# A change to a kernel

A Trainium2 kernel in raw Bass. Each change is traced through the code before it is run; then its result is given, and at the end why.

## The inputs

From the reference program:

~~~python
kernel_name = 'mk_xattn_ffn_d1_seqx_r2_4f4bd9'
~~~

The reference program's inputs, by name, type and shape:

~~~text
x: float32 [8, 512, 2048]
ctx_4096: float32 [8, 512, 2048]
L0_ffn_A_w: float32 [512, 2048]
L0_ffn_B_w: float32 [2048, 512]
L0_ffn_Wq_w: float32 [16, 2048]
L0_ffn_keys: float32 [64, 16]
~~~

## The kernel

This version passes the check below. Parts that the changes do not touch are left out, as marked.

~~~python
from contextlib import ExitStack
import numpy as np
import concourse.bass as bass
from concourse import mybir
F32 = mybir.dt.float32
F32R = mybir.dt.float32r
ALU = mybir.AluOpType
ACT = mybir.ActivationFunctionType
B, L, D = 8, 512, 2048
P = 128
CH = 512
GPB = D // CH
# ... lines 13 to 18 left out
NFFN, EXPERTS, RANK, RDIM, TOPE = 512, 64, 8, 16, 16
# ... lines 20 to 22 left out
KD = D // P
KN = NFFN // P
# ... lines 25 to 28 left out
def transform_tables():
# ... lines 30 to 64 left out
    for par in range(2):
        for fn in (cos, sin):
            for half in range(2):
# ... lines 68 to 75 left out
                elif half == 0:
# ... lines 77 to 104 left out
def build_program(nc, x, ctx, a_w, b_w, wq_w, keys, tables, out):
    with ExitStack() as st:
        place = [st]
        def sb(name, shape, dt=F32):
            return place[0].enter_context(nc.sbuf_tensor(name, shape, dt))
# ... lines 110 to 114 left out
        def sem(name):
            return st.enter_context(nc.semaphore(name))
        ident, pace = sb("ident", [P, P]), sb("pace", [P, 32])
        bn_x, norm_x = sb("bn_x", [P, LT, GPB, 6]), [sb(f"norm_x{n}", [P, LT, 2]) for n in range(2)]
        rstd2, shift2 = sb("rstd2", [P, TT]), sb("shift2", [P, TT])
        early = ExitStack()
        place[0] = early
        xfs, v_cyc, v_neg = [None, None], [None, None], [None, None]
        xfs[0], half_fold, stat_in = sb("xf0", [P, 4, CH]), sb("half_fold", [P, 4, CH]), sb("stat_in", [P, LT, CH])
        xfs[1], vf = sb("xf1", [P, 4, CH]), sb("vf", [P, 4, CH])
        fwd, v_last = sb("fwd", [P, 13, P]), sb("v_last", [P, CH])
        v_cyc[0], v_neg[0] = sb("v_cyc0", [P, 6, CH]), sb("v_neg0", [P, 6, CH])
        p_f, lags = sb("p_f", [P, 4, CH]), sb("lags", [P, 2, L])
        e, pick = sb("e", [P, CT, L]), sb("pick", [P, CT, L])
        v_neg[1], v_cyc[1] = sb("v_neg1", [P, 6, CH]), sb("v_cyc1", [P, 6, CH])
        w_hi, w_lo = sb("w_hi", [P, LT, CH], F32R), sb("w_lo", [P, LT, CH], F32R)
        wts_hi, wts_lo = sb("wts_hi", [P, 16, P], F32R), sb("wts_lo", [P, 16, P], F32R)
        prod = sb("prod", [P, 2, 4, CH])
        r_f, back = sb("r_f", [P, 8, CH]), sb("back", [P, 12, P])
        att_sb = sb("att_sb", [P, 4, CH])
        ones, rstd, shift = sb("ones", [P, 2]), sb("rstd", [P, LT]), sb("shift", [P, LT])
        consts = sb("consts", [P, 1 + LT])
        top, exp_top = sb("top", [P, CT, 16]), sb("exp_top", [P, CT, TOPK])
        neg_max, exp_sum, inv_sum = sb("neg_max", [P, CT]), sb("exp_sum", [P, CT]), sb("inv_sum", [P, CT])
        evac_ps = [ps(f"evac{s}", [P, CH]) for s in range(2)]
        lag_ps = [ps(f"lag{s}", [P, L]) for s in range(2)]
        pair_ps = ps("pair", [P, 4, CH])
        early.close()
        place[0] = st
        rows = [sb(f"rows{n}", [P, D]) for n in range(2)]
        xin, cin = sb("xin", [P, D // 2]), sb("cin", [P, D // 2])
# ... lines 146 to 153 stand in the diff
        score_exp, gate = sb("score_exp", [P, EXPERTS]), sb("gate", [P, EXPERTS])
        zg = sb("zg", [P, NFFN])
        zt_hi, zt_lo = sb("zt_hi", [P, KN, P], F32R), sb("zt_lo", [P, KN, P], F32R)
        b_in = under("b_in", [P, 4, KN, 512])
        b_lo, b_hi = sb("b_lo", [P, 4, KN, 512], F32R), sb("b_hi", [P, 4, KN, 512], F32R)
        tp_ps = [ps(f"tp{n}", [P, 4, P]) for n in range(2)]
        z_ps, sc_ps, zt_ps = ps("z", [P, NFFN]), ps("score_sums", [P, 512]), ps("zt", [P, KN, P])
        out_ps = [ps(f"out{n}", [P, 512]) for n in range(2)]
        start_loaded, tables_loaded, fwd_loaded, tables_split = (
            sem("start_loaded"), sem("tables_loaded"), sem("fwd_loaded"), sem("tables_split"))
        stat_loaded, stat_used = sem("stat_loaded"), sem("stat_used")
        norm_step, root_done, norm_ready = sem("norm_step"), sem("root_done"), sem("norm_ready")
        consts_set = sem("consts_set")
        x_loaded = [sem(f"x_loaded{n}") for n in range(2)]
        v_loaded, last_loaded, normed = sem("v_loaded"), sem("last_loaded"), sem("normed")
        x_half, x_ready, v_half, v_ready = sem("x_half"), sem("x_ready"), sem("v_half"), sem("v_ready")
        evac_ready, evac_act, evac_dve, minus_done = sem("evac_ready"), sem("evac_act"), sem("evac_dve"), sem("minus_done")
        dc_ready, dc_put = sem("dc_ready"), sem("dc_put")
        w_hi_done, w_lo_done = sem("w_hi_done"), sem("w_lo_done")
        pair_ready, prod_ready, add_done = sem("pair_ready"), sem("prod_ready"), sem("add_done")
        lag_ready, odd_copied, corr_summed = sem("lag_ready"), sem("odd_copied"), sem("corr_summed")
        topk_step, exp_done, inv_done, picked = sem("topk_step"), sem("exp_done"), sem("inv_done"), sem("picked")
        weighted, w_folded = sem("weighted"), sem("w_folded")
        even_copied, att_done, stored = sem("even_copied"), sem("att_done"), sem("stored")
        rows_loaded = [[sem(f"rows_loaded{n}_{h}") for h in range(2)] for n in range(RING)]
        small_loaded, xin_loaded, out_stored = sem("small_loaded"), sem("xin_loaded"), sem("out_stored")
        cin_loaded, c_added = sem("cin_loaded"), sem("c_added")
        part_loaded = [sem(f"part_loaded{n}") for n in range(PARTS)]
# ... lines 182 to 188 stand in the diff
        z_ready, zg_ready, zt_ready, zt_hi_done, zt_lo_done = (
            sem("z_ready"), sem("zg_ready"), sem("zt_ready"), sem("zt_hi_done"), sem("zt_lo_done"))
        out_ready, out_taken = sem("out_ready"), sem("out_taken")
        x_t = x.rearrange("b (j p) d -> b p j d", p=P)
        ctx_t = ctx.rearrange("b (j p) d -> b p j d", p=P)
        att_t = out.rearrange("b (j p) d -> b p j d", p=P)
        x_halves = x.rearrange("b l d -> (b l) d").rearrange("(h p) d -> h p d", p=P // 2)
        out_quarters, out_eighths = (out.rearrange("b l d -> (b l) d").rearrange("(h p) d -> h p d", p=P // n) for n in (4, 8))
        out_halves = out.rearrange("b l d -> (b l) d").rearrange("(h p) d -> h p d", p=P // 2)
        def at_tile(arr, t, pieces=2):
            return arr[bass.ds(pieces * t, pieces)].rearrange("h p d -> (h p) d")
        def quarter(r, off):
            return (3 + r + off) % GPB, (3 + r + off) // GPB
        def at_group(arr, k, r, off):
            q, later = quarter(r, off)
            return arr[bass.ds(k + later, 1), :, :, q * CH:(q + 1) * CH].rearrange("o p j c -> (o p) j c")
        def turned(l):
            return (evac_ps[0][:], pair_ps[:, 2, :], pair_ps[:, 3, :], evac_ps[1][:])[l]
        def left_in(t):
            return evac_ps[t][:] if t < 2 else lag_ps[t - 2][:]
        def is_step(i, n):
            return isinstance(i, int) and i == n
        def evac_cyc(i, n):
            return n if is_step(i, 0) else 12 * i - 4 + n
        def evac_neg(i, n):
            return 4 + n if is_step(i, 0) else 12 * i + n
        def evac_wt(i, n):
            return 12 * i + 4 + n - (8 if is_step(i, GROUPS) else 0)
# ... lines 217 to 220 left out
        def pair_out(i, n):
            return 8 * i + n - (2 if is_step(i, GROUPS) else 0)
        def prod_x(i, n):
            return n if is_step(i, 0) else 6 * i - 4 + n
        def prod_w(i, n):
            return 6 * i - 2 + n - (2 if is_step(i, GROUPS) else 0)
# ... lines 227 to 244 left out
        HALVES = (slice(0, D // 2), slice(D // 2, D))
# ... lines 246 to 249 left out
        def tp_at(t, q):
            return 4 * t + q
        def out_at(t, q):
            return 4 * t + q
        def later_tile(u):
            return not (isinstance(u, int) and u + 2 >= TT)
# ... lines 256 to 267 left out
        def _(sp):
# ... lines 269 to 292 left out
            def body(k, r, a, b, f, s):
                i = 4 * k + 3 + r
                if i + 2 < GROUPS:
                    sp.wait_ge(pair_ready, pair_x(i, 1) + 1)
# ... lines 297 to 332 left out
            def last_group(i):
                sp.wait_ge(stored, 16 * GPB)
                sp.wait_ge(pair_ready, pair_x(i - 1, 1) + 1)
                sp.wait_ge(stat_used, LT * (1 + GPB * (B - 1)))
                for h in range(2):
                    load_rows(0, 0, h)
                load_others(0, 0, 0)
                sp.wait_ge(v_ready, i + 1)
                for h in range(2):
                    load_rows(0, 1, h)
                sp.wait_ge(pair_ready, pair_x(i, 1) + 1)
                load_part(0)
                sp.wait_ge(evac_ready, evac_neg(i, 3) + 1)
                sp.wait_ge(dc_ready, i + 1)
                load_part(1)
                load_part(2)
                load_others(0, 0, 1)
                sp.wait_ge(prod_ready, prod_w(i, 3) + 1)
                sp.wait_ge(dc_put, i)
                load_part(3)
                load_others(0, 1, 0)
            def last_step(i):
                sp.wait_ge(evac_ready, evac_wt(i, 3) + 1)
                for h in range(2):
                    load_rows(0, 2, h)
                load_others(0, 1, 1)
                sp.wait_ge(prod_ready, prod_w(i, 1) + 1)
                for h in range(2):
                    load_rows(0, 3, h)
                sp.wait_ge(pair_ready, pair_w(i, 3) + 1)
# ... lines 363 to 371 stand in the diff
            def tile_step(u, k, r, a, b, f):
                if later_tile(u) and not (isinstance(u, int) and u < 2):
                    sp.wait_ge(out_stored, 16 * (2 * u - 2))
                    load_rows(k, 3 + r, 1)
                if later_tile(u):
                    load_others(k, 3 + r, 1)
                if later_tile(u + 1):
                    load_others(k, 4 + r, 0)
                if is_step(u, 1):
                    sp.wait_ge(stored, 16 * GROUPS)
                if b:
                    store_half(u, r, 0)
                    if later_tile(u + 1):
                        sp.wait_ge(out_stored, 16 * (2 * u - 1))
                        load_rows(k, 4 + r, 0)
                    store_half(u, r, 1)
            each_tile(sp, tile_step)
            sp.wait_ge(out_stored, 2 * 16 * TT)
        @block.tensor
        def _(pe):
            def split_mm(out, lhs_hi, lhs_lo, rhs_hi, rhs_lo, start, stop):
                nc.tensor.matmul(out, lhs_hi, rhs_hi, start=start, stop=False)
                nc.tensor.matmul(out, lhs_hi, rhs_lo, start=False, stop=False)
                return nc.tensor.matmul(out, lhs_lo, rhs_hi, start=False, stop=stop)
            def turn_tile(t, q):
                if q == 0:
# ... lines 398 to 407 stand in the diff
                def ctx_cyclic():
                    pe.wait_ge(v_ready, i + 1)
                    for n, fold in enumerate((0, 3, 2, 1)):
                        if n < 2:
                            if not is_step(i, 0):
                                pe.wait_ge(picked, CT * (i - 1) + n + 1)
                        else:
                            pe.wait_ge(evac_act, 6 * i + n - 1)
                        nc.tensor.matmul(evac_ps[n % 2][:], fwd[:, n, :], vf[:, fold, :], start=True, stop=True).then_inc(evac_ready, 1)
                def x_spectrum(n):
                    if n == 0:
                        pe.wait_ge(x_ready, i + 1)
                    if is_step(i, 1):
                        pe.wait_ge(prod_ready, prod_x(0, n) + 1)
                    elif not is_step(i, 0):
                        if n == 0:
                            pe.wait_ge(even_copied, i - 1)
                        else:
                            pe.wait_ge(att_done, i - 1)
                    for part, (t, fold) in enumerate(((4, 0), (1, 3)) if n == 0 else ((2, 2), (3, 1))):
                        last = nc.tensor.matmul(pair_ps[:, 2 * n + part, :], fwd[:, t, :], xfs[i % 2][:, fold, :], start=True, stop=True)
                    last.then_inc(pair_ready, 1)
                def ctx_negacyclic():
                    for n in range(4):
                        if n < 3:
                            pe.wait_ge(evac_act, 6 * i + 3 + n)
                        else:
                            pe.wait_ge(evac_dve, 2 * i + 1)
# ... lines 436 to 439 left out
                def turn_weights():
# ... lines 441 to 443 left out
                    for l in range(LT):
                        if l == 0 and a:
                            pe.wait_ge(evac_act, 6 * i + 6)
                        elif l == 1 and a:
                            pe.wait_ge(prod_ready, prod_x(i, 1) + 1)
                        elif l == 1:
                            pe.wait_ge(att_done, i - 1)
                        elif l == 3 and a:
                            pe.wait_ge(evac_dve, 2 * i + 2)
                        for t in range(CT):
                            last = nc.tensor.transpose(turned(l)[:, t * P:(t + 1) * P], pick[:, t, l * P:(l + 1) * P], ident[:])
                        last.then_inc(evac_ready, 1)
                def corr(tiles):
                    if is_step(i, 0):
                        pe.wait_ge(tables_loaded, 16 * 5)
                    pe.wait_ge(add_done, prod_x(i, 1) + 1)
                    for t in tiles:
                        if t >= 2:
                            pe.wait_ge(corr_summed, corr_at(i, t - 2, 1))
                        elif not is_step(i, 0):
                            pe.wait_ge(picked, CT * (i - 1) + 3 + t)
                        ch = slice(t * P, (t + 1) * P)
                        for part, cols in enumerate((slice(0, L // 2), slice(L // 2, L))):
                            for par in range(2):
                                last = nc.tensor.matmul(lag_ps[t % 2][:, cols], p_f[:, 2 * par + part, ch], lags[:, par, cols],
                                                        start=par == 0, stop=par == 1)
                        last.then_inc(lag_ready, 1)
                def weights_spectrum(n):
                    blk = W_BLOCKS[n]
                    if n >= 2:
                        pe.wait_ge(prod_ready, prod_w(i, n - 2) + 1)
                    elif a:
                        pe.wait_ge(prod_ready, prod_x(i, n) + 1)
                    elif n == 0:
# ... lines 478 to 483 left out
                    for part, first in sorted(enumerate((cos_in, sin_in)), key=lambda pf: pf[1]):
                        if n == 0:
                            pe.wait_ge(w_lo_done, LT * (i - 1) + first + 2)
                        for h in range(2):
                            t = 4 * blk + 2 * part + h
                            last = split_mm(pair_ps[:, 2 * (n % 2) + part, :], wts_hi[:, t, :], wts_lo[:, t, :],
                                            w_hi[:, first + h, :], w_lo[:, first + h, :], h == 0, h == 1)
                    last.then_inc(pair_ready, 1)
                def out_row(bank, n):
                    row = ((5, 7, 0), (4, 6, 1), (5, 7, 2), (4, 6, 3))[bank][n]
                    return nc.tensor.matmul(pair_ps[:, bank, :], back[:, 3 * bank + n, :], r_f[:, row, :], start=n == 0, stop=n == 2)
                if a:
                    ctx_cyclic()
                    x_spectrum(0)
                    x_spectrum(1)
                    ctx_negacyclic()
                if b:
                    turn_weights()
                if a:
                    corr((0, 1))
                if b:
                    for n in range(4):
                        weights_spectrum(n)
                if is_step(i, GROUPS):
                    turn_tile(0, 0)
                    turn_tile(0, 1)
                if a:
                    corr((2, 3))
                if b:
                    pe.wait_ge(prod_ready, prod_w(i, 2) + 1)
                    pe.wait_ge(add_done, prod_w(i, 1) + 1)
                    for bank in (0, 1):
                        out_row(bank, 0)
                        out_row(bank, 1)
                    pe.wait_ge(prod_ready, prod_w(i, 3) + 1)
                    for bank in (2, 3):
                        out_row(bank, 0)
# ... lines 521 to 550 stand in the diff
                    pe.wait_ge(zg_ready, u)
                    for m in range(KN):
# ... lines 553 to 566 stand in the diff
                def out_bank(q):
                    if is_step(u, 1) and q == 0:
                        pe.wait_ge(part_hi, PARTS)
                        pe.wait_ge(part_lo, PARTS)
                    if not (is_step(u, 1) and q < 2):
                        pe.wait_ge(out_taken, out_at(u - 1, q) - 1)
                    for m in range(KN):
                        last = split_mm(out_ps[q % 2][:], zt_hi[:, m, :], zt_lo[:, m, :],
                                        b_hi[:, q, m, :], b_lo[:, q, m, :], m == 0, m == KN - 1)
                    last.then_inc(out_ready, 1)
                if f:
                    turn_tile(u + 1, 0)
                    turn_tile(u + 1, 1)
                if b:
                    pe.wait_ge(zt_hi_done, u)
                    pe.wait_ge(zt_lo_done, u)
# ... lines 583 to 592 stand in the diff
            each_tile(pe, tile_step)
        @block.vector
        def _(dve):
            held = [0]
            def hold(sem_, value):
                dve.wait_ge(sem_, value)
                nc.vector.memset(pace[:, held[0] % 32:held[0] % 32 + 1], 0.0)
                held[0] += 1
            def statistics(src, q, n, tiles=range(LT)):
                for j in tiles:
                    op = nc.vector.bn_stats(bn_x[:, j, q, :], src[:, j, :])
                    if n is not None:
                        op.then_inc(stat_used, 1)
            def means(m):
                if not is_step(m, 0):
                    hold(norm_ready, NORM_OPS * m)
                for j in range(LT):
                    nc.vector.bn_aggr(norm_x[0][:, j, :], bn_x[:, j, :, :].rearrange("p g s -> p (g s)")).then_inc(norm_step, 1)
            def invert(m):
                dve.wait_ge(root_done, 3 * m + 3)
                nc.vector.reciprocal(norm_x[1][:, :, 1], norm_x[1][:, :, 1]).then_inc(norm_step, 1)
            dve.wait_ge(start_loaded, 16 * GPB)
            for q, buf in enumerate((e[:], pick[:], p_f[:], r_f[:, 4:8, :])):
                statistics(buf, q, None)
            nc.vector.memset(pace[:], 0.0).then_inc(stat_used, LT)
            hold(stat_used, LT)
            means(0)
            invert(0)
            mean2, root2, near2 = norm_x[0][:, 0, :], norm_x[1][:, 0, 0:1], norm_x[1][:, 0, 1:2]
            bn_x2 = bn_x[:, 0, :, :]
            def part_low(n):
                dve.wait_ge(part_hi, n + 1)
                nc.vector.tensor_tensor(part_of(n, a_lo, b_lo), part_of(n, a_in, b_in), part_of(n, a_hi, b_hi).bitcast(F32),
                                        ALU.subtract).then_inc(part_lo, 1)
# ... lines 627 to 633 stand in the diff
                for q in (2 * h, 2 * h + 1):
                    nc.vector.bn_stats(bn_x2[:, q, :], rows[slot][:, q * 512:(q + 1) * 512]).then_inc(stat2_step, 1)
            def tile_mean(t):
                hold(stat2_step, 9 * t + 4)
                nc.vector.bn_aggr(mean2, bn_x2.rearrange("p g s -> p (g s)")).then_inc(stat2_step, 1)
                dve.wait_ge(stat2_step, 9 * t + 5)
                nc.vector.tensor_scalar(root2, mean2[:, 1:2], EPS, None, ALU.add).then_inc(stat2_step, 1)
            def tile_normalizer(t):
                col = bass.ds(t, 1)
                dve.wait_ge(root2_done, t + 1)
                nc.vector.reciprocal(near2, near2).then_inc(stat2_step, 1)
                dve.wait_ge(stat2_step, 9 * t + 7)
                nc.vector.tensor_tensor(root2, root2, near2, ALU.mult).then_inc(stat2_step, 1)
                dve.wait_ge(stat2_step, 9 * t + 8)
                nc.vector.scalar_tensor_tensor(root2, root2, -0.5, near2, ALU.mult, ALU.mult).then_inc(stat2_step, 1)
                dve.wait_ge(stat2_step, 9 * t + 9)
                nc.vector.scalar_tensor_tensor(rstd2[:, col], root2, 1.5, near2, ALU.add, ALU.mult).then_inc(norm2_ready, 1)
                dve.wait_ge(norm2_ready, 2 * t + 1)
                nc.vector.scalar_tensor_tensor(shift2[:, col], mean2[:, 0:1], -1.0, rstd2[:, col],
                                               ALU.mult, ALU.mult).then_inc(norm2_ready, 1)
            def body(k, r, a, b, f, s):
                i = 4 * k + 3 + r
                cur, before = (r + 1) % 2, r % 2
                def products(idx, pair, vs, plus_one):
                    c_ps, s_ps = (pair_ps[:, 2 * pair + part, :].unsqueeze(1).broadcast_to((P, 2, CH)) for part in range(2))
                    slot = prod[:, pair, :, :]
                    if not (isinstance(idx, int) and idx < 2):
                        dve.wait_ge(add_done, idx - 1)
# ... lines 662 to 685 left out
                def topk(t, stage):
# ... lines 687 to 689 left out
                    elif stage == 1:
                        dve.wait_ge(topk_step, topk_at(i, t, 0))
                        op = nc.vector.tensor_scalar(neg_max[:, t:t + 1], top[:, t, 0:1], -1.0, None, ALU.mult)
                    elif stage == 2:
                        op = nc.vector.match_replace(pick[:, t, :], top[:, t, 0:8], e[:, t, :], NEG)
                    elif stage == 3:
                        hold(topk_step, topk_at(i, t, 2))
                        op = nc.vector.max(top[:, t, 8:16], pick[:, t, :])
                    elif stage == 4:
# ... lines 699 to 724 left out
                if a:
                    for n in range(2):
                        dve.wait_ge(pair_ready, pair_x(i, n) + 1)
# ... lines 728 to 763 left out
                if b:
                    for n in range(4):
                        blk = W_BLOCKS[n]
                        dve.wait_ge(pair_ready, pair_w(i, n) + 1)
# ... lines 768 to 773 left out
                        products(prod_w(i, n), n % 2, vs, blk < 2)
# ... lines 775 to 780 left out
                    tile_low(0, 1)
                    part_low(0)
                    tile_low(0, 2)
                    tile_low(0, 3)
                    part_low(1)
                    part_low(2)
                if a:
                    topk_stages((0, 1), range(6))
                    for t in (0, 1):
                        choose(t)
                    sums_of((2, 3))
                    topk_stages((2, 3), range(4))
                if is_step(i, GROUPS - 1):
                    choose_last()
                if b:
                    dve.wait_ge(even_copied, i)
                    dve.wait_ge(pair_ready, pair_out(i, 1) + 1)
                    nc.vector.tensor_tensor(att_sb[:, 0:2, :], att_sb[:, 2:4, :], pair_ps[:, 2:4, :], ALU.add)
                    nc.vector.tensor_tensor(att_sb[:, 2:4, :], att_sb[:, 2:4, :], pair_ps[:, 2:4, :], ALU.subtract).then_inc(att_done, 1)
                if a and not is_step(i, GROUPS - 1):
                    choose_last()
                if last_step:
                    part_low(3)
                    half_statistics(1, 1, 0)
                    half_statistics(1, 1, 1)
                    tile_mean(1)
                    tile_normalizer(1)
            steps(body)
# ... lines 809 to 815 stand in the diff
                    nc.vector.tensor_scalar(best_neg[:], best[:, 0:1], -1.0, None, ALU.mult).then_inc(route_step, 1)
                    nc.vector.match_replace(rest[:], best[:, 0:8], scores[:], NEG).then_inc(route_step, 1)
                    hold(route_step, 5 * u + 3)
                    nc.vector.max(best[:, 8:16], rest[:]).then_inc(route_step, 1)
                    hold(route_step, 5 * u + 4)
                    nc.vector.match_replace(rest[:], best[:, 8:16], rest[:], NEG).then_inc(route_step, 1)
                if b:
                    dve.wait_ge(zt_hi_done, u)
                    nc.vector.tensor_tensor(zt_lo[:], zt_ps[:], zt_hi[:].bitcast(F32), ALU.subtract).then_inc(zt_lo_done, 1)
                if a:
                    dve.wait_ge(gate_exp, 2 * u + 2)
                    nc.vector.reciprocal(gate_inv[:], gate_sum[:]).then_inc(gate_step, 1)
                    dve.wait_ge(gate_step, 2 * u + 1)
                    dve.wait_ge(route_step, 5 * u + 5)
                    nc.vector.tensor_scalar(gate[:], rest[:], NEG, gate_inv[:], ALU.is_equal, ALU.mult).then_inc(gate_step, 1)
                    dve.wait_ge(gate_step, 2 * u + 2)
                    nc.vector.tensor_tensor(gate[:], gate[:], score_exp[:], ALU.mult).then_inc(gate_ready, 1)
                if not b:
                    part_low(4)
                    part_low(5)
                if a:
                    dve.wait_ge(gate_ready, u + 1)
                    dve.wait_ge(z_ready, u + 1)
                    if b:
                        dve.wait_ge(zt_ready, u)
                    nc.vector.tensor_tensor(zg[:].rearrange("p (e r) -> p e r", r=RANK),
                                            z_ps[:].rearrange("p (e r) -> p e r", r=RANK),
                                            gate[:].unsqueeze(2).broadcast_to((P, EXPERTS, RANK)), ALU.mult).then_inc(zg_ready, 1)
# ... lines 844 to 864 left out
                    half_statistics(u + 2, (r + 3) % RING, 0)
                if later_tile(u):
                    half_statistics(u + 2, (r + 3) % RING, 1)
                    tile_mean(u + 2)
                add_out(2)
                add_out(3)
                if later_tile(u):
                    tile_normalizer(u + 2)
            each_tile(dve, tile_step)
        @block.scalar
        def _(act):
            def norm(k, r, off, tiles):
                for j in tiles:
                    t = slice(j, j + 1)
                    part = xfs[(3 + r + off) % 2][:, j, :]
                    nc.scalar.activation(part, part, ACT.Identity, bias=shift[:, t], scale=rstd[:, t]).then_inc(normed, 1)
            def norm_inputs(k, r, off):
                g = 4 * k + 3 + r + off
                act.wait_ge(x_loaded[g % 2], 16 * (g // 2 + 1))
                act.wait_ge(norm_ready, NORM_OPS * (k + quarter(r, off)[1]) + NORM_OPS)
            def root(m):
                mv, y = norm_x
                act.wait_ge(norm_step, NORM_STEPS * m + LT)
                nc.scalar.activation(y[:, :, 0], mv[:, :, 1], ACT.Identity, bias=consts[:, 0:1], scale=-0.5).then_inc(root_done, 1)
                nc.scalar.activation(mv[:, :, 0], mv[:, :, 0], ACT.Copy, scale=-1.0).then_inc(root_done, 1)
                act.wait_ge(root_done, 3 * m + 1)
                nc.scalar.activation(y[:, :, 1], y[:, :, 0], ACT.Sqrt, scale=-2.0).then_inc(root_done, 1)
            def part_high(n):
# ... lines 893 to 900 stand in the diff
            def norm_tile(t, slot):
                act.wait_ge(norm2_ready, 2 * t + 2)
                col = bass.ds(t, 1)
                nc.scalar.activation(xn[:], rows[slot][:], ACT.Identity, bias=shift2[:, col],
                                     scale=rstd2[:, col]).then_inc(xn_ready, 1)
            act.wait_ge(consts_set, 2)
            root(0)
            norm_inputs(-1, 1, 0)
            norm(-1, 1, 0, range(LT))
            def body(k, r, a, b, f, s):
                i = 4 * k + 3 + r
                cur, before = (r + 1) % 2, r % 2
                def evac_from(bank, n, dst):
                    act.wait_ge(evac_ready, n + 1)
                    nc.scalar.activation(dst, evac_ps[bank][:], ACT.Copy).then_inc(evac_act, 1)
                def minus(dst, src, n):
                    act.wait_ge(evac_act, n)
                    nc.scalar.activation(dst, src, ACT.Copy, scale=-1.0).then_inc(minus_done, 1)
                def weigh(g, t):
                    act.wait_ge(inv_done, CT * g + t + 1)
                    act.wait_ge(picked, CT * g + t + 1)
                    nc.scalar.activation(e[:, t, :], e[:, t, :], ACT.Copy, scale=inv_sum[:, t:t + 1]).then_inc(weighted, 1)
                def odd_copies(tiles):
                    for t in tiles:
                        act.wait_ge(lag_ready, CT * i + t + 1)
                        nc.scalar.activation(e[:, t, L // 2:L], lag_ps[t % 2][:, L // 2:L], ACT.Copy).then_inc(odd_copied, 1)
                def big_exp(g, t):
                    act.wait_ge(topk_step, topk_at(g, t, 2))
# ... lines 929 to 933 left out
                if a:
                    if b and not is_step(i, 1):
                        act.wait_ge(prod_ready, prod_w(i - 1, 3) + 1)
                    for part in range(2):
                        evac_from(part, evac_cyc(i, part), v_cyc[cur][:, part, :])
# ... lines 939 to 943 left out
                if a:
                    for part in range(2):
                        evac_from(part, evac_cyc(i, 2 + part), v_cyc[cur][:, 3 + part, :])
# ... lines 947 to 959 left out
                if is_step(i, 0):
                    act.wait_ge(tables_loaded, 16 * 5)
                    nc.scalar.activation(wts_hi[:].rearrange("p n m -> p (n m)"),
                                         r_f[:, 0:4, :].rearrange("p n c -> p (n c)"), ACT.Copy).then_inc(tables_split, 1)
                if b:
                    for l in range(LT):
                        act.wait_ge(evac_ready, evac_wt(i, l) + 1)
                        nc.scalar.activation(w_hi[:, l, :], turned(l), ACT.Copy).then_inc(w_hi_done, 1)
# ... lines 968 to 974 left out
                if is_step(i, GROUPS):
                    act.wait_ge(prod_ready, prod_w(i - 1, 3) + 1)
                    part_high(0)
                    part_high(1)
                    tile_root(0)
                    act.wait_ge(lag_ready, CT * GROUPS)
                    part_high(2)
                    act.wait_ge(prod_ready, prod_w(i, 1) + 1)
                    norm_tile(0, 0)
                    act.wait_ge(w_folded, 3 * CT * GROUPS)
                    part_high(3)
                if b:
                    act.wait_ge(add_done, prod_w(i, 2) + 1)
                    act.wait_ge(dc_ready, i)
                    nc.scalar.activation(r_f[0:1, 0, :], v_cyc[before][0:1, 0, :], ACT.Copy).then_inc(dc_put, 1)
                if a:
                    for t in (0, 1):
                        big_exp(i, t)
                    for t in (0, 1):
                        top_exp(i, t)
                    odd_copies((2, 3))
                    for t in (0, 1):
                        weigh(i, t)
                if is_step(i, GROUPS - 1):
                    for t in (2, 3):
                        big_exp(i, t)
                    for t in (2, 3):
                        top_exp(i, t)
                    for t in (2, 3):
                        weigh(i, t)
                if is_step(i, GROUPS):
                    act.wait_ge(prod_ready, prod_w(i, 3) + 1)
                    act.wait_ge(dc_put, i)
                    for q in range(3):
                        tile_high(0, q)
                if b:
                    act.wait_ge(pair_ready, pair_out(i, 0) + 1)
                    if not is_step(i, 1):
                        act.wait_ge(stored, 16 * (i - 1))
                    nc.scalar.activation(att_sb[:, 2:4, :], pair_ps[:, 0:2, :], ACT.Copy).then_inc(even_copied, 1)
                if is_step(i, GROUPS):
                    tile_high(0, 3)
                    tile_root(1)
# ... lines 1018 to 1027 stand in the diff
                if b:
                    act.wait_ge(zt_ready, u)
                    if not is_step(u, 1):
                        act.wait_ge(out_ready, out_at(u - 2, 3) + 1)
                    nc.scalar.activation(zt_hi[:], zt_ps[:], ACT.Copy).then_inc(zt_hi_done, 1)
                if a:
                    act.wait_ge(route_step, 5 * u + 3)
                    if b:
                        act.wait_ge(gate_ready, u)
                    nc.scalar.activation(score_exp[:], scores[:], ACT.Exp, bias=best_neg[:]).then_inc(gate_exp, 1)
                    act.wait_ge(route_step, 5 * u + 4)
                    nc.scalar.activation(best_exp[:], best[:], ACT.Exp, bias=best_neg[:], accum_out=gate_sum[:]).then_inc(gate_exp, 1)
                if not b:
                    act.wait_ge(pair_ready, pair_out(GROUPS, 1) + 1)
                    part_high(4)
                    part_high(5)
                if f:
                    for q in range(4):
                        if q == 0 and a:
                            act.wait_ge(z_ready, u + 1)
                        tile_high(u + 1, q)
                if not b:
                    act.wait_ge(stored, 16 * GROUPS)
                    part_high(6)
                    part_high(7)
                if later_tile(u):
                    tile_root(u + 2)
            each_tile(act, tile_step)
        @block.gpsimd
        def _(pool):
            def begin_fold_x(g):
                xf = xfs[g % 2]
                pool.wait_ge(normed, LT * g + LT)
                if g == 1:
                    pool.wait_ge(x_ready, 1)
                else:
                    pool.wait_ge(v_ready, max(g, 1))
                nc.gpsimd.tensor_tensor(half_fold[:, 0:2, :], xf[:, 0:4:2, :], xf[:, 1:4:2, :], ALU.add)
                nc.gpsimd.tensor_tensor(half_fold[:, 2:4, :], xf[:, 0:4:2, :], xf[:, 1:4:2, :], ALU.subtract).then_inc(x_half, 1)
            def end_fold_x(g):
                xf = xfs[g % 2]
                pool.wait_ge(x_half, g + 1)
                nc.gpsimd.tensor_tensor(xf[:, 0:2, :], half_fold[:, 0:4:2, :], half_fold[:, 1:4:2, :], ALU.add)
                nc.gpsimd.tensor_tensor(xf[:, 2:4, :], half_fold[:, 0:4:2, :], half_fold[:, 1:4:2, :], ALU.subtract).then_inc(x_ready, 1)
            def begin_fold_v(g):
                pool.wait_ge(v_loaded, 16 * g + 16)
                if not is_step(g, 0):
                    pool.wait_ge(x_ready, g + 1)
                nc.gpsimd.tensor_tensor(half_fold[:, 0:2, :], vf[:, 0:4:2, :], vf[:, 1:4:2, :], ALU.add)
            def end_fold_v(g):
                nc.gpsimd.tensor_tensor(half_fold[:, 2:4, :], vf[:, 0:4:2, :], vf[:, 1:4:2, :], ALU.subtract).then_inc(v_half, 1)
                pool.wait_ge(v_half, g + 1)
                nc.gpsimd.tensor_tensor(vf[:, 0:2, :], half_fold[:, 0:4:2, :], half_fold[:, 1:4:2, :], ALU.add)
                nc.gpsimd.tensor_tensor(vf[:, 2:4, :], half_fold[:, 0:4:2, :], half_fold[:, 1:4:2, :], ALU.subtract).then_inc(v_ready, 1)
            def add_products(idx, slot, dst):
                pool.wait_ge(prod_ready, idx + 1)
                nc.gpsimd.tensor_tensor(dst, prod[:, slot, 0:2, :], prod[:, slot, 2:4, :], ALU.add).then_inc(add_done, 1)
# ... lines 1085 to 1124 left out
            def body(k, r, a, b, f, s):
# ... lines 1126 to 1148 left out
                if b:
                    if not is_step(i, 1):
                        pool.wait_ge(pair_ready, pair_out(i - 1, 1) + 1)
                    for n in range(4):
                        blk = W_BLOCKS[n]
                        add_products(prod_w(i, n), n % 2, r_f[:, 2 * blk:2 * blk + 2, :])
# ... lines 1155 to 1170 left out
def laid_out(name, a):
    if name in _INS[:2]:
        return a[:, ROWS, :]
    if name == "L0_ffn_A_w":
        return a.reshape(NFFN, 4, 4, P).transpose(1, 3, 2, 0).reshape(4, P, D)
    if name == "L0_ffn_B_w":
        return a.reshape(4, 512, KN, P).transpose(0, 3, 2, 1).reshape(4, P, D)
    if name == "L0_ffn_Wq_w":
        wide = np.zeros((P, KD, 32), a.dtype)
        wide[:, :, :RDIM] = a.reshape(RDIM, KD, P).transpose(2, 1, 0)
        return wide.reshape(P, KD * 32)
    tall = np.zeros((4, 32, EXPERTS), a.dtype)
    tall[:, :RDIM] = a.T
    return tall.reshape(P, EXPERTS)
def kernel(**inputs):
# ... lines 1186 to 1198 left out
    out = nc.dram_tensor("out_0_dram", (B, L, D), _mybir.dt.float32, kind="ExternalOutput").ap()
# ... lines 1200 to 1202 left out
~~~

## The check

Each version is built for the chip and then run in the instruction-level simulator with its race detector on. The run must end, and the outputs must be finite and agree with the reference within bounds. A version can fail by a data race, a semaphore race, a deadlock, NaN or inf, wrong values, a read of memory that it has not written, or a refusal by the build. The simulator fills memory that was never written with NaN and refuses most reads of bytes that still belong to an earlier tile.

## Change 1, to the kernel above

~~~diff
--- before.py
+++ after.py
@@ -146,8 +146,8 @@
         a_in = under("a_in", [P, KD, NFFN])
         a_lo, a_hi = sb("a_lo", [P, KD, NFFN], F32R), sb("a_hi", [P, KD, NFFN], F32R)
         rows += [sb(f"rows{n}", [P, D]) for n in range(2, RING)]
-        xn, xt = sb("xn", [P, D]), sb("xt", [P, 2, KD, P], F32R)
-        wq, keys4, q_sb = sb("wq", [P, KD, 32]), sb("keys4", [P, EXPERTS]), sb("q_sb", [P, 2, P])
+        xn, xt, xt_full = sb("xn", [P, D]), sb("xt", [P, 2, KD, P], F32R), sb("xt_full", [P, 2, 4, P])
+        wq, keys4, q_sb = sb("wq", [P, KD, 32]), sb("keys4", [P, EXPERTS]), sb("q_sb", [P, P])
         best, best_neg, best_exp = sb("best", [P, TOPE]), sb("best_neg", [P, 1]), sb("best_exp", [P, TOPE])
         gate_sum, gate_inv = sb("gate_sum", [P, 1]), sb("gate_inv", [P, 1])
         scores, rest = sb("scores", [P, EXPERTS]), sb("rest", [P, EXPERTS])
@@ -182,7 +182,8 @@
         part_hi, part_lo = sem("part_hi"), sem("part_lo")
         x2_added, stat2_step, root2_done, norm2_ready = (
             sem("x2_added"), sem("stat2_step"), sem("root2_done"), sem("norm2_ready"))
-        xn_ready, tp_ready, tp_hi, tp_lo = sem("xn_ready"), sem("tp_ready"), sem("tp_hi"), sem("tp_lo")
+        xn_ready, tp_ready = sem("xn_ready"), sem("tp_ready")
+        tp_hi, tp_lo, tp_full = sem("tp_hi"), sem("tp_lo"), sem("tp_full")
         q_ready, q_copied, sc_ready, sc_copied = sem("q_ready"), sem("q_copied"), sem("sc_ready"), sem("sc_copied")
         route_step, gate_exp, gate_step, gate_ready = (
             sem("route_step"), sem("gate_exp"), sem("gate_step"), sem("gate_ready"))
@@ -363,9 +364,10 @@
                 sp.dma_start(wq[:].rearrange("p m r -> p (m r)"), wq_w).then_inc(small_loaded, 16)
                 sp.dma_start(keys4[:], keys).then_inc(small_loaded, 16)
                 load_part(4)
+                sp.wait_ge(add_done, prod_w(i, 3) + 1)
                 load_part(5)
-                sp.wait_ge(add_done, prod_w(i, 3) + 1)
                 load_part(6)
+                sp.wait_ge(pair_ready, pair_out(i, 1) + 1)
                 load_part(7)
                 load_others(0, 2, 0)
             steps(body)
@@ -398,10 +400,22 @@
                     pe.wait_ge(xn_ready, t + 1)
                 n = tp_at(t, q)
                 if not (isinstance(n, int) and n < 2):
-                    pe.wait_ge(tp_lo, n - 1)
+                    pe.wait_ge(tp_full, n - 1)
                 for m in range(4):
                     last = nc.tensor.transpose(tp_ps[q % 2][:, m, :], xn[:, (4 * q + m) * P:(4 * q + m + 1) * P], ident[:])
                 last.then_inc(tp_ready, 1)
+            def queries(t, q):
+                if is_step(t, 0):
+                    if q == 0:
+                        pe.wait_ge(small_loaded, 32)
+                elif q == 0:
+                    pe.wait_ge(sc_copied, t)
+                    pe.wait_ge(q_copied, t)
+                pe.wait_ge(tp_full, tp_at(t, q) + 1)
+                for j in range(4):
+                    last = nc.tensor.matmul(sc_ps[32 * j:32 * j + 32, 0:P], wq[:, 4 * q + j, :], xt_full[:, q % 2, j, :],
+                                            start=q == 0, stop=q == 3)
+                last.then_inc(q_ready, 1)
             pe.wait_ge(fwd_loaded, 16)
             def body(k, r, a, b, f, s):
                 i = 4 * k + 3 + r
@@ -521,30 +535,22 @@
                         out_row(bank, 1)
                     if is_step(i, GROUPS):
                         turn_tile(0, 2)
+                        queries(0, 0)
                     pe.wait_ge(add_done, prod_w(i, 2) + 1)
                     pe.wait_ge(dc_put, i)
                     out_row(0, 2)
                     out_row(1, 2).then_inc(pair_ready, 1)
                     if is_step(i, GROUPS):
                         turn_tile(0, 3)
+                        queries(0, 1)
                     pe.wait_ge(add_done, prod_w(i, 3) + 1)
                     out_row(2, 2)
                     out_row(3, 2).then_inc(pair_ready, 1)
             steps(body)
             def tile_step(u, k, r, a, b, f):
                 if a:
-                    pe.wait_ge(tp_hi, tp_at(u, 3) + 1)
-                    pe.wait_ge(tp_lo, tp_at(u, 3) + 1)
-                    if is_step(u, 0):
-                        pe.wait_ge(small_loaded, 32)
-                    else:
-                        pe.wait_ge(sc_copied, u)
-                    for g in range(KD // 4):
-                        for j in range(4):
-                            kt = 4 * g + j
-                            last = nc.tensor.matmul(sc_ps[32 * j:32 * j + 32, 0:2 * P], wq[:, kt, :], xt[:, :, kt, :].bitcast(F32),
-                                                    start=g == 0, stop=g == KD // 4 - 1)
-                    last.then_inc(q_ready, 1)
+                    queries(u, 2)
+                    queries(u, 3)
                 if b:
                     if is_step(u, 1):
                         pe.wait_ge(att_done, GROUPS)
@@ -553,14 +559,15 @@
                         last = nc.tensor.transpose(zt_ps[:, m, :], zg[:, m * P:(m + 1) * P], ident[:])
                     last.then_inc(zt_ready, 1)
                 if a:
+                    pe.wait_ge(tp_hi, tp_at(u, 3) + 1)
+                    pe.wait_ge(tp_lo, tp_at(u, 3) + 1)
                     for kt in range(KD):
                         if is_step(u, 0) and kt % 4 == 0:
                             pe.wait_ge(part_hi, kt // 4 + 1)
                             pe.wait_ge(part_lo, kt // 4 + 1)
                         if kt == 4:
                             pe.wait_ge(q_copied, u + 1)
-                            nc.tensor.matmul(sc_ps[:, 2 * P:2 * P + EXPERTS], q_sb[:, 0, :], keys4[:], start=True, stop=False)
-                            nc.tensor.matmul(sc_ps[:, 2 * P:2 * P + EXPERTS], q_sb[:, 1, :], keys4[:], start=False, stop=True).then_inc(sc_ready, 1)
+                            nc.tensor.matmul(sc_ps[:, P:P + EXPERTS], q_sb[:], keys4[:], start=True, stop=True).then_inc(sc_ready, 1)
                         last = split_mm(z_ps[:], xt[:, 0, kt, :], xt[:, 1, kt, :], a_hi[:, kt, :], a_lo[:, kt, :],
                                         kt == 0, kt == KD - 1)
                     last.then_inc(z_ready, 1)
@@ -583,10 +590,12 @@
                     out_bank(0)
                 if f:
                     turn_tile(u + 1, 2)
+                    queries(u + 1, 0)
                 if b:
                     out_bank(1)
                 if f:
                     turn_tile(u + 1, 3)
+                    queries(u + 1, 1)
                 if b:
                     out_bank(2)
                     out_bank(3)
@@ -627,7 +636,7 @@
             def tile_low(t, q):
                 dve.wait_ge(tp_hi, tp_at(t, q) + 1)
                 part = slice(4 * q, 4 * q + 4)
-                nc.vector.tensor_tensor(xt[:, 1, part, :], tp_ps[q % 2][:], xt[:, 0, part, :].bitcast(F32),
+                nc.vector.tensor_tensor(xt[:, 1, part, :], xt_full[:, q % 2, :, :], xt[:, 0, part, :].bitcast(F32),
                                         ALU.subtract).then_inc(tp_lo, 1)
             def half_statistics(t, slot, h):
                 dve.wait_ge(x2_added, 2 * t + h + 1)
@@ -809,7 +818,7 @@
             def tile_step(u, k, r, a, b, f):
                 if a:
                     dve.wait_ge(sc_ready, u + 1)
-                    nc.vector.tensor_copy(scores[:], sc_ps[:, 2 * P:2 * P + EXPERTS]).then_inc(sc_copied, 1)
+                    nc.vector.tensor_copy(scores[:], sc_ps[:, P:P + EXPERTS]).then_inc(sc_copied, 1)
                     hold(sc_copied, u + 1)
                     nc.vector.max(best[:, 0:8], scores[:]).then_inc(route_step, 1)
                     dve.wait_ge(route_step, 5 * u + 1)
@@ -893,8 +902,14 @@
                 act.wait_ge(part_loaded[n], 16)
                 nc.scalar.activation(part_of(n, a_hi, b_hi), part_of(n, a_in, b_in), ACT.Copy).then_inc(part_hi, 1)
             def tile_high(t, q):
-                act.wait_ge(tp_ready, tp_at(t, q) + 1)
-                nc.scalar.activation(xt[:, 0, 4 * q:4 * q + 4, :], tp_ps[q % 2][:], ACT.Copy).then_inc(tp_hi, 1)
+                n = tp_at(t, q)
+                if not (isinstance(n, int) and n < 2):
+                    act.wait_ge(q_ready, n - 1)
+                    act.wait_ge(tp_lo, n - 1)
+                act.wait_ge(tp_ready, n + 1)
+                nc.scalar.activation(xt_full[:, q % 2, :, :], tp_ps[q % 2][:], ACT.Copy).then_inc(tp_full, 1)
+                act.wait_ge(tp_full, n + 1)
+                nc.scalar.activation(xt[:, 0, 4 * q:4 * q + 4, :], xt_full[:, q % 2, :, :], ACT.Copy).then_inc(tp_hi, 1)
             def tile_root(t):
                 act.wait_ge(stat2_step, 9 * t + 6)
                 nc.scalar.activation(norm_x[1][:, 0, 1:2], norm_x[1][:, 0, 0:1], ACT.Sqrt).then_inc(root2_done, 1)
@@ -1018,10 +1033,10 @@
             steps(body)
             def tile_step(u, k, r, a, b, f):
                 if a:
-                    act.wait_ge(q_ready, u + 1)
+                    act.wait_ge(q_ready, 4 * u + 4)
                     if b:
                         act.wait_ge(sc_ready, u)
-                    nc.scalar.activation(q_sb[:].rearrange("p s t -> p (s t)"), sc_ps[:, 0:2 * P], ACT.Copy).then_inc(q_copied, 1)
+                    nc.scalar.activation(q_sb[:], sc_ps[:, 0:P], ACT.Copy).then_inc(q_copied, 1)
                 if f and a:
                     act.wait_ge(tp_ready, tp_at(u, 3) + 1)
                     norm_tile(u + 1, (r + 2) % RING)
~~~

### Trace

1. Hunks in order.
- Buffers: `xt_full` [P,2,4,P] is added (4096 B per partition), and `q_sb` shrinks from 1024 to 512 B. Everything allocated after them moves up.
- Semaphores: `tp_full` is new.
- SP: the `add_done` wait moves before `load_part(5)`, and a `pair_ready` wait precedes `load_part(7)`.
- PE: `turn_tile` waits on `tp_full`. `queries(t, q)` accumulates into `sc_ps[.., 0:P]` and increments `q_ready` four times per tile. It is called twice in the last step and twice around the `out_bank` calls, and twice at the start of each tile step.
- PE: the `tp_hi`/`tp_lo` waits move to the z loop. The score matmul becomes one, into columns P:P+EXPERTS.
- DVE: `tile_low` reads `xt_full`, and the scores copy changes columns.
- ACT: `tile_high` becomes two copies. The `q_sb` copy waits `4*u + 4`.

2. Space. Persistent buffers: 512+128+384+64+256 = 1344 B, taking 32 tiles.
- Late buffers, relative to that base: rows0-1, xin and cin end at 24576; `a_lo`/`a_hi` at 90112; rows2-3 at 106496 (RING 4); `xn` at 114688; `xt` at 131072; `xt_full` at 135168; `wq` at 137216; `keys4` at 137472; `q_sb` at 137984.
- The small best/gate tiles take 140 B, or 224 padded to 32, ending at 138208. scores, rest, score_exp and gate end at 139232, `zg` at 141280, the `zt` pair at 145376, `b_lo` at 178144, `b_hi` at 210912.
- `under` is not printed; it is taken to share the bytes of the following `_lo` buffer.
- The total is 212256 B. The Trainium skill's SBUF page gives about 208 KiB usable, so a few hundred bytes remain.

3. Which early bytes does the shift expose? Early relative offsets: `w_hi` 127488–135680, `w_lo` to 143872, `wts_hi` to 152064, `wts_lo` to 160256, `prod` to 176640, `r_f` to 193024, `back` to 199168, `att_sb` to 207360, then the small statistics.
- `xt_full` lies in `w_hi`. Its first write is `tile_high(0,0)`, behind `act.wait_ge(prod_ready, prod_w(i, 3) + 1)`. DVE made that product after `pair_ready` of the fourth `weights_spectrum`, the last reader of `w_hi`.
- `wq` and `keys4` lie in `w_hi`/`w_lo`. Their DMAs follow `sp.wait_ge(pair_ready, pair_w(i, 3) + 1)`, after those same reads.

4. Parts of b, 8192 B each.
- Part 4 is 145376–153568: the wts buffers only, dead at that point.
- Part 5 reaches 161760, now inside `prod` slot 0. `sp.wait_ge(add_done, prod_w(i, 3) + 1)` now stands before it.
- Part 6 stays in `prod`.
- Part 7 is 169952–178144, touching `r_f` row 0 (176640–178688). Row 0 is read by `out_row(0, 2)`, and the added `pair_out(i, 1) + 1` wait covers it.

5. `b_hi` moved too. Parts 4 and 5 cover 178144–194528: `r_f` and the head of `back`. ACT waits `pair_out(GROUPS, 1) + 1`, after the last matmul reading either.
- Parts 6 and 7 cover the rest of `back`, `att_sb` and now the small statistics. `act.wait_ge(stored, 16 * GROUPS)` precedes them. The last store needs the last `att_done`, on DVE after every top-k stage, and that needs PE and Pool work following all weighting. The printed users of the statistics are finished by then.

6. PSUM: does `sc_ps` start too early? In allocation order it shares the bank of `lag_ps[1]`. `queries(0, 0)` runs in step GROUPS, where `a` is false, so no new `corr` runs. `left_in(3)` also names that bank; `weigh` waits `picked` for all tiles of the last group, and the transposed weights that PE consumed before `prod_w(i, 3)` come from it. The detail of lines 441–443 is left out, but `w_folded` and `weighted` are its visible carriers. The bank is idle by the first query.

7. Accumulation. Each `start=q == 0` matmul writes 32 partitions, one quadrant per j. The PSUM page says `first_mm` clears a bank × quadrant. Could the score matmul's start clear an open query sum? PE's order is queries(u,0..3), score(u), queries(u+1,0). PE matmuls complete in program order, so the groups never interleave. `pe.wait_ge(q_copied, u + 1)` orders ACT's read before the score write; `sc_copied` and `q_copied` order both reads before `queries(u+1, 0)`.

8. `xt_full` slots. For n = 0 and 1 there is no wait, and none is needed. For n = 2 ACT waits `q_ready` 1 and `tp_lo` 1, the two other-engine readers of n = 0. For n = 5, slot 1, it waits for 4 of each, covering n = 3. ACT's own earlier reader is covered by the same `tp_lo` wait, since `tile_low` itself waited for that reader's `tp_hi`, and the intra-tile read waits `tp_full` n + 1. `tile_low` waits `tp_hi`, after both ACT copies. `tp_ps` is now read by ACT only, so `tp_full` n - 1 suffices for its reuse.

9. Deadlock in the last step? PE: turn(0,2) needs `tp_full` 1, and queries(0,0) needs `small_loaded` 32 and `tp_full` 1. ACT's `tile_high(0, 0)` needs only the earlier turn(0,0) and `dc_put`, already issued. `tile_high(0, 2)` needs queries(0,0), turn(0,2) and `tile_low(0, 0)`, whose call is in left-out lines.
- PE then makes pair_out 0, ACT copies the even banks, and `tile_high(0, 3)` takes queries(0,1), which needs `tp_full` 2 only. DVE's `tile_low(0, 3)` is satisfied and `att_done` follows. SP's new wait needs nothing from SP's later loads.

10. A middle tile, u = 5: turn(6,2) wants `tp_full` 25, from `tile_high(6, 0)`; queries(6,0) wants the same count plus `sc_copied` 6 and `q_copied` 6. `tile_high(6, 2)` wants `q_ready` 25, given before `out_bank(1)`. turn(6,3) and queries(6,1) both want `tp_full` 26. So queries add no ACT dependency later than the neighbouring turn, and the DVE dependency formerly in turn now sits in ACT. At u = 6, `q_ready` 28 is reached by queries(6,3). With u = 31, `f` is false and no further turn is made.

11. Removed waits. The z loop regained `tp_hi` and `tp_lo` of quarter 3. `xt` reuse keeps `z_ready`. Query operands are fp32 SBUF with 32 columns, legal as before; full fp32 replaces the hi and lo halves, so values agree.

12. Weighing: no fault was found. The riskiest access is `load_part(7)` over `r_f` row 0, closed by `sp.wait_ge(pair_ready, pair_out(i, 1) + 1)`; the narrow space total is second. A pass is expected.

Verdict before the run: it passes the check (chance of passing: 84 in 100).

### Result

The version passed the check. It also gave the right result on a Trainium2 chip.

## Why change 1 passed

A near version failed with a data race:

~~~text
PsumBankConflict: PSUM bank conflict (core 0): DVE READ(tp0) and the earlier Activation READ(tp0) both use PSUM bank 0, partitions 0-31, and nothing orders them: the earlier instruction is Activation instruction #1184 and engine DVE is only synchronized with Activation instructions through #1183.
Prior Instruction I-15515 : ACT Activation out=[dt.float32@xt_full_set:[[1024, 128], [1, 512]]] in=[dt.float32@tp0_set:[[512, 128], [1, 512]], 0, 1, 0] func=ActivationFunctionType.Copy  update:S[tp_full]++1
[cut]
~~~

From that version to this one (the hunks that bear on the fault; 4 others are left out):

~~~diff
--- before.py
+++ after.py
@@ -400,5 +401,4 @@
                 n = tp_at(t, q)
                 if not (isinstance(n, int) and n < 2):
-                    pe.wait_ge(tp_lo, n - 1)
                     pe.wait_ge(tp_full, n - 1)
                 for m in range(4):
@@ -637,5 +637,5 @@
                 dve.wait_ge(tp_hi, tp_at(t, q) + 1)
                 part = slice(4 * q, 4 * q + 4)
-                nc.vector.tensor_tensor(xt[:, 1, part, :], tp_ps[q % 2][:], xt[:, 0, part, :].bitcast(F32),
+                nc.vector.tensor_tensor(xt[:, 1, part, :], xt_full[:, q % 2, :, :], xt[:, 0, part, :].bitcast(F32),
                                         ALU.subtract).then_inc(tp_lo, 1)
             def half_statistics(t, slot, h):
@@ -903,11 +903,12 @@
                 nc.scalar.activation(part_of(n, a_hi, b_hi), part_of(n, a_in, b_in), ACT.Copy).then_inc(part_hi, 1)
             def tile_high(t, q):
-                act.wait_ge(tp_ready, tp_at(t, q) + 1)
-                nc.scalar.activation(xt[:, 0, 4 * q:4 * q + 4, :], tp_ps[q % 2][:], ACT.Copy).then_inc(tp_hi, 1)
-            def tile_full(t, q):
                 n = tp_at(t, q)
                 if not (isinstance(n, int) and n < 2):
                     act.wait_ge(q_ready, n - 1)
+                    act.wait_ge(tp_lo, n - 1)
+                act.wait_ge(tp_ready, n + 1)
                 nc.scalar.activation(xt_full[:, q % 2, :, :], tp_ps[q % 2][:], ACT.Copy).then_inc(tp_full, 1)
+                act.wait_ge(tp_full, n + 1)
+                nc.scalar.activation(xt[:, 0, 4 * q:4 * q + 4, :], xt_full[:, q % 2, :, :], ACT.Copy).then_inc(tp_hi, 1)
             def tile_root(t):
                 act.wait_ge(stat2_step, 9 * t + 6)
~~~

The easiest place to break is the reading of `tp_ps`. The near version adds a second ACT copy out of the same PSUM bank, so its DVE reader there must be ordered against two ACT reads.

In the passing version `tile_high` holds the only two-copy chain: ACT copies `tp_ps[q % 2]` into `xt_full`, waits on `tp_full`, then makes `xt` from `xt_full`. `tile_low` subtracts with `xt_full[:, q % 2, :, :]`, so DVE no longer touches the bank. `turn_tile` can then free the bank on `tp_full, n - 1` alone.

In the near version `tile_low` still read `tp_ps[q % 2][:]` after `dve.wait_ge(tp_hi, ...)`, while a separate `tile_full` read the same bank after the `tp_hi` increment. The message fits: the prior instruction is the Activation into `xt_full` from `tp0` with `update:S[tp_full]++1`, number #1184, and DVE is synchronized only through #1183, likely the `tp_hi` copy.

That two unordered reads of one bank by different engines conflict is the rule in the message. The Trainium skill's PSUM page says the same, reads against reads included.

Moving DVE onto `xt_full` makes slot reuse the new risk. `act.wait_ge(tp_lo, n - 1)` and `act.wait_ge(q_ready, n - 1)` close it.

The trace in hindsight. The forecast was right. Step 8 decided it: it found ACT the sole reader of `tp_ps` and recounted the slot waits correctly (n = 2 waits for 1, n = 5 for 4).

Step 9 has one false "only": "`tile_high(0, 0)` needs only the earlier turn(0,0) and `dc_put`". ACT also waits `act.wait_ge(prod_ready, prod_w(i, 3) + 1)`, which step 3 quotes; it does not change the deadlock finding.

The byte totals recount: 212256 against about 208 KiB, leaving a few hundred bytes. Step 2 assumed what `under` does. Steps 6 and 9 leaned on left-out lines for the top-k path and `tile_low(0, 0)`. The pass settles the space and last-step deadlock doubts for this build.

To carry over. When a change adds a second copy out of a PSUM bank, list every engine that reads that bank and check that each pair of reads by different engines is ordered, since a semaphore raised by the first copy does not cover the second.
